# A change to a kernel

A Trainium2 kernel in raw Bass. Each change is traced through the code before it is run; then its result is given, and at the end why.

## The inputs

From the reference program:

~~~python
kernel_name = 'mk_cond_seq_d2_seqx_r2_78c132'
~~~

The reference program's inputs, by name, type and shape:

~~~text
x: float32 [4, 1024, 512]
cond_1024: float32 [4, 512]
L0_cond_ada_w: float32 [512, 3072]
L0_cond_ada_b: float32 [3072]
L0_cond_ssm_w1: float32 [512, 512]
L0_cond_ssm_b1: float32 [512]
L0_cond_ssm_w2: float32 [512, 512]
L0_cond_ssm_b2: float32 [512]
L0_cond_ff_w1: float32 [512, 1024]
L0_cond_ff_b1: float32 [1024]
L0_cond_ff_w2: float32 [1024, 512]
L0_cond_ff_b2: float32 [512]
L1_cond_ln_g: float32 [512]
L1_cond_ln_b: float32 [512]
L1_cond_Wg: float32 [512, 512]
L1_cond_bg: float32 [512]
L1_cond_Wb: float32 [512, 512]
L1_cond_bb: float32 [512]
L1_cond_Wqkv: float32 [1536, 512]
L1_cond_bqkv: float32 [1536]
L1_cond_Wp: float32 [512, 512]
L1_cond_bp: float32 [512]
L1_cond_W1: float32 [2048, 512]
L1_cond_b1: float32 [2048]
L1_cond_W2: float32 [512, 2048]
L1_cond_b2: float32 [512]
~~~

## The kernel

This version passes the check below. Parts that the changes do not touch are left out, as marked.

~~~python
from contextlib import ExitStack
import concourse.bass as bass
from concourse import mybir
P = 128
B, N, D = 4, 1024, 512
T = B * N
FF = 2 * D
H, HD = 16, 32
KT = D // P
FT = FF // P
CH = 512
NCH = T // CH
TT = CH // P
# ... lines 14 to 19 left out
A_RING = 4
# ... lines 21 to 48 left out
def early(nc, *specs):
    with ExitStack() as ctx:
        return [ctx.enter_context(nc.sbuf_tensor(*spec)) for spec in specs]
# ... lines 52 to 59 left out
def load_attended(eng, sh, s):
    for k in range(KT):
        eng.dma_start(sh.projection_a[s % A_RING][:, k].bitcast(F32),
                      sh.at_d[KT * (s // QH) + k, s % QH]).then_inc(sh.a_loaded[s % A_RING], 16)
def load_residual(eng, sh, s):
    eng.dma_start(sh.projection_x[s % A_RING], sh.x2_d[s * CH:(s + 1) * CH].rearrange("(t p) d -> p t d", p=P)).then_inc(sh.x_loaded[s % A_RING], 16)
def load_style(eng, sh, b):
    for i in range(2):
        eng.dma_start(sh.style[:, b % 2, i], sh.rows_d[2 + i, b].partition_broadcast(P)).then_inc(sh.st_loaded[b % 2], 16)
def project_chunk(pe, sh, s):
    a = sh.projection_a[s % A_RING]
    pe.wait_ge(sh.a_loaded[s % A_RING], 16 * KT * (s // A_RING + 1))
# ... lines 72 to 83 left out
def setup_stage(nc, sh, x_in, cond_t, ada_w, wg_t, wb_t, row_bias, lngb, colpack, neg_mask, ident_in, weights):
    with ExitStack() as ctx:
        def sb(name, shape, dt=F32):
            return ctx.enter_context(nc.sbuf_tensor(name, shape, dt))
        def sem(name):
            return ctx.enter_context(nc.semaphore(name))
        SLOTS = 4
        mod_w = sb("mod_w", [P, SLOTS, KT, D])
        cond = sb("cond", [P, KT, B])
        silu = sb("silu", [P, KT, B])
        rows = sb("rows", [B, 12, D])
        lngb4 = sb("lngb4", [B, 2, D])
        br_raw = sb("br_raw", [2, D])
        br_hi = sb("br_hi", [2, D], F32R)
        mask2 = sb("su_mask2", [2, 1])
        stats = sb("su_stats", [P, TT, 6])
        mv = sb("su_mv", [P, TT, 2])
        ve = sb("su_ve", [P, TT])
        rstd = sb("su_rstd", [P, TT])
# ... lines 103 to 124 left out
        block = ctx.enter_context(nc.Block())
        @block.sync
        def _(sp):
            for n in range(8):
                if n >= SLOTS:
                    sp.wait_ge(row_ps_ready, n - SLOTS + 1)
                row = ROW_ORDER[n]
                src = ada_w[:, row * D:(row + 1) * D] if row < 6 else (wg_t if row == GAMMA else wb_t)
                sp.dma_start(mod_w[:, n % SLOTS], src.rearrange("(k p) n -> p k n", p=P)).then_inc(mod_w_loaded[n % SLOTS], 16)
                if n in (4, 5):
                    sp.dma_start(raw_view(n - 4), weights[n - 4]).then_inc(raw_loaded[n - 4], 16)
        @block.scalar
        def _(act):
            act.dma_start(cond[:], cond_t).then_inc(cond_loaded, 16)
            act.dma_start(rows[:, 0:8, :], row_bias.partition_broadcast(B)).then_inc(consts_loaded, 16)
            act.dma_start(lngb4[:], lngb.partition_broadcast(B)).then_inc(consts_loaded, 16)
            act.dma_start(sh.cols[:], colpack).then_inc(consts_loaded, 16)
            act.dma_start(rows[:, BIAS_MSA:BIAS_MLP + 1, :], sh.biasrows_in[R_B2:R_FB2 + 1].partition_broadcast(B)).then_inc(consts_loaded, 16)
            act.dma_start(br_raw[:], sh.biasrows_in[R_BP].partition_broadcast(2)).then_inc(consts_loaded, 16)
            act.dma_start(mask2[:], neg_mask).then_inc(consts_loaded, 16)
            act.dma_start(sh.ident[:], ident_in).then_inc(consts_loaded, 16)
            act.dma_start(sh.xa[:], x_in[0:CH].rearrange("(t p) d -> p t d", p=P)).then_inc(x_loaded, 16)
            act.wait_ge(cond_loaded, 16)
            nc.scalar.activation(silu[:], cond[:], ACT.Silu).then_inc(silu_ready, 1)
            for n in range(2):
                act.wait_ge(raw_loaded[n], 16)
                nc.scalar.copy(sh.w0[:, HI, n, :], sh.w0_raw[:, LO, n, :]).then_inc(w_hi, 1)
        @block.tensor
        def _(pe):
            def turn_rows():
                pe.wait_ge(rows_ready, 6)
                pe.wait_ge(gb_step, 3)
                pe.wait_ge(consts_loaded, 7 * 16)
                for i, row in enumerate(TURNED):
                    for k in range(KT):
                        at = (i * KT + k) * B
                        last = pe.transpose(ps[0][:, at:at + B], rows[:, row, k * P:(k + 1) * P], sh.ident[0:B, 0:B])
                last.then_inc(turned_ready, 1)
            pe.wait_ge(cond_loaded, 16)
            for n, row in enumerate(ROW_ORDER):
                if n == 2:
                    pe.wait_ge(silu_ready, 1)
                if n == 7:
                    turn_rows()
                pe.wait_ge(mod_w_loaded[n % SLOTS], 16 * (n // SLOTS + 1))
                act_t = silu if row < 6 else cond
                for k in range(KT):
                    last = pe.matmul(ps[n][0:B, :], act_t[:, k, :], mod_w[:, n % SLOTS, k, :], start=k == 0, stop=k == KT - 1)
                last.then_inc(row_ps_ready, 1)
        @block.vector
        def _(dve):
# ... lines 176 to 186 left out
            for t in range(TT):
                dve.wait_ge(stats_ready, t + 1)
                nc.vector.bn_aggr(mv[:, t, :], stats[:, t, :]).then_inc(mv_ready, 1)
            dve.wait_ge(rstd_ready, 1)
            for t in range(TT):
                nc.vector.tensor_scalar(sh.xn1[:, t, :], sh.xa[:, t, :], mv[:, t, 0:1], rstd[:, t:t + 1],
# ... lines 193 to 213 left out
        @block.gpsimd
        def _(pool):
            nc.gpsimd.memset(sh.minus_half[:], -0.5)
            nc.gpsimd.memset(sh.eps[:, 0], L0_EPS)
            nc.gpsimd.memset(sh.eps[:, 1], L1_EPS).then_inc(ve_ready, 1)
            pool.wait_ge(mv_ready, TT)
            pool.wait_ge(ve_ready, 1)
            nc.gpsimd.tensor_tensor(ve[:], mv[:, :, 1], sh.eps[:, 0], ALU.add).then_inc(ve_ready, 1)
            pool.wait_ge(ve_ready, 2)
            nc.gpsimd.tensor_tensor(rstd[:], ve[:], sh.minus_half[:], ALU.pow).then_inc(rstd_ready, 1)
            pool.wait_ge(gb_step, 3)
            for row in SPREAD_ORDER:
                if row in ROW_ORDER:
                    pool.wait_ge(rows_ready, ROW_ORDER.index(row) + 1)
                elif row in (BIAS_MSA, BIAS_MLP):
                    pool.wait_ge(bias_gated, 1 if row == BIAS_MSA else 2)
                pool.dma_start(sh.rows_d[SPREAD.index(row)], rows[:, row, :]).then_inc(rows_stored, 16)
            pool.wait_ge(rows_stored, 16 * len(SPREAD))
            pool.wait_ge(mod_ready, 1)
            pool.wait_ge(xn_ready, TT)
            pool.wait_ge(w_lo, 2)
def l0_stage(nc, sh, x_in, weights, wqkv):
    with ExitStack() as ctx:
        def sb(name, shape, dt=F32):
            return ctx.enter_context(nc.sbuf_tensor(name, shape, dt))
        def sem(name):
            return ctx.enter_context(nc.semaphore(name))
        x = sh.xa
        x1 = sb("l0_x1", [P, 2, TT, D])
# ... lines 243 to 247 left out
        gate = sb("l0_gate", [P, 2, D])
        gated_bias = sb("l0_gated_bias", [P, 2, D])
        stats = sb("l0_stats", [P, 2, TT, 6])
        mv = sb("l0_mv", [P, 2, TT, 2])
        ve = sb("l0_ve", [P, 2, TT])
        rstd = sb("l0_rstd", [P, 2, TT])
# ... lines 254 to 284 left out
        fw2 = [sh.w0[:, a, 4:6, :].rearrange("p a (k n) -> p (a k) n", n=D) for a in (HI, LO)]
        x_v = x_in.rearrange("(s t p) d -> s p t d", s=NCH, p=P)
        x2_v = sh.x2_d.rearrange("(s t p) d -> s p t d", s=NCH, p=P)
# ... lines 288 to 296 left out
        block = ctx.enter_context(nc.Block())
        @block.sync
        def _(sp):
# ... lines 300 to 304 left out
            def step(s, parity, b_next, first, last):
# ... lines 306 to 310 left out
                if not first:
                    store(s - 1, 1 - parity)
                    if parity == 0 and not last:
                        load_gate(1, b_next)
            def store(s, slot):
                if isinstance(s, int) and s == NCH - 1:
                    for t in range(TT):
                        sp.wait_ge(x2_ready, TT * s + t + 1)
                        sp.dma_start(x2_v[s][:, t], x1[:, slot, t]).then_inc(x1_free, 16)
                    return
                sp.wait_ge(x2_ready, TT * (s + 1))
                sp.dma_start(x2_v[s], x1[:, slot]).then_inc(x1_free, 16)
# ... lines 323 to 333 left out
            step(NCH - 1, 1, None, False, True)
            sp.wait_ge(x1_ready, TT * NCH)
            sp.wait_ge(x1_free, 16 * NCH)
# ... lines 337 to 339 left out
            sp.wait_ge(f1_done, FT * NCH)
            load_qkv(2)
            store(NCH - 1, 1)
            sp.wait_ge(first_x2_loaded, 16)
            sp.wait_ge(x1_free, 16 * (NCH - 1 + TT + 2))
        @block.tensor
        def _(pe):
# ... lines 347 to 422 left out
            step(NCH - 1, 1, False, True)
            second_ff(NCH - 1, banks(0, 0), U_F1 - KT)
        @block.scalar
        def _(act):
# ... lines 427 to 457 left out
            step(NCH - 1, 1, B - 1, None, True)
            act.wait_ge(f1_done, FT * NCH)
# ... lines 460 to 462 left out
        @block.vector
        def _(dve):
# ... lines 465 to 468 left out
            def ln_stats(which, s, src):
# ... lines 470 to 472 left out
                for t in range(TT):
                    wait_apart(dve, sh.dve_passed, [(stats_ready[which], TT * s + t + 1)])
                    nc.vector.bn_aggr(mv[:, which, t, :], stats[:, which, t, :]).then_inc(mv_ready[which], 1)
            def ln_apply(which, s, src, dst=None):
                dst = xn[which] if dst is None else dst
                dve.wait_ge(rstd_ready[which], s + which)
                for t in range(TT):
                    if which == 1 and not (isinstance(s, int) and s == 0):
                        dve.wait_ge(turned[which], TT * (s - 1) + t + 1)
                    nc.vector.tensor_scalar(dst[:, t, :], src[:, t, :], mv[:, which, t, 0:1], rstd[:, which, t:t + 1],
# ... lines 483 to 524 left out
            step(NCH - 1, 1, B - 1, B - 1, False, True)
# ... lines 526 to 529 left out
            ln_stats(0, NCH, x)
            ln_apply(0, NCH, x, xn[1])
            second_residual(NCH - 1, 1, banks(0, 0), B - 1)
        @block.gpsimd
        def _(pool):
# ... lines 535 to 539 left out
            def inv_std(which, s, eps=0):
                s = s - (1 - which)
                pool.wait_ge(mv_ready[which], TT * (s + 1))
                nc.gpsimd.tensor_tensor(ve[:, which, :], mv[:, which, :, 1], sh.eps[:, eps], ALU.add).then_inc(ve_ready[which], 1)
                pool.wait_ge(ve_ready[which], s + 1)
                nc.gpsimd.tensor_tensor(rstd[:, which, :], ve[:, which, :], sh.minus_half[:], ALU.pow).then_inc(rstd_ready[which], 1)
# ... lines 546 to 578 left out
            step(NCH - 1, 1, B - 1, B - 1, True)
            add_gated_bias(1, NCH - 1, B - 1, x1[:, 1])
            inv_std(0, NCH, eps=1)
def qkv_stage(nc, sh):
    with ExitStack() as ctx:
        def sb(name, shape, dt=F32):
            return ctx.enter_context(nc.sbuf_tensor(name, shape, dt))
        def sem(name):
            return ctx.enter_context(nc.semaphore(name))
        NM = 2 * KT
        w = sh.w0[:, :, 0:3].rearrange("p a c (k n) -> p a c k n", k=KT)
        x = [sh.xa, sb("qk_x", [P, TT, D])]
# ... lines 591 to 594 left out
        v = sb("qk_v", [P, TT, D])
        bv = sb("qk_bv", [P, D])
        stats = sb("qk_stats", [P, TT, 6])
        mv = sb("qk_mv", [P, TT, 2])
        ve = sb("qk_ve", [P, TT])
        rstd = sb("qk_rstd", [P, TT])
# ... lines 601 to 613 left out
        x_v = sh.x2_d.rearrange("(s t p) d -> s p t d", s=NCH, p=P)
        block = ctx.enter_context(nc.Block())
        @block.sync
        def _(sp):
            def load_x(s, slot):
                sp.dma_start(x[slot][:], x_v[s]).then_inc(x_loaded[slot], 16)
            def step(b, half):
                s = 2 * b + half
                for m in range(NM):
                    sp.wait_ge(qk_lo, NM * s + m + 1)
                    dst = sh.qk_d[m // KT, :, KT * b + m % KT, :, half * CH:(half + 1) * CH]
                    sp.dma_start(dst.rearrange("h p n -> p h n"), qk[:, m].bitcast(F32)).then_inc(qk_free, 16)
            load_x(1, 1)
            with sp.Fori(0, B - 1) as b:
                for half in range(2):
                    sp.wait_ge(xn_ready, TT * (2 * b + half + 1))
                    load_x(2 * b + half + 2, half)
                    step(b, half)
            sp.wait_ge(qk_free, 16 * NM * 3)
            load_stack(sp, sh, sh.early_qs, sh.early_ks, 0, RING - 1)
            step(B - 1, 0)
            step(B - 1, 1)
            sp.wait_ge(qk_free, 16 * NM * (NCH + 1))
            sp.wait_ge(sh.stack_loaded[RING - 1], 16 * STACK_LOADS)
        @block.tensor
        def _(pe):
# ... lines 640 to 682 left out
            step(NCH - 1, 1, True)
        @block.scalar
        def _(act):
            def styled(s, b):
                for k in range(KT):
                    waits = [(turned, TT * (s + 1))]
                    if not (isinstance(s, int) and s == 0):
                        waits += [(gt_hi, KT * (s - 1) + k + 1), (gt_lo, KT * (s - 1) + k + 1)]
                    wait_apart(act, sh.act_passed, waits)
                    nc.scalar.activation(gt[:, k, :], ps[k][:], ACT.Identity,
                                         bias=sh.mod[:, 5, k, bass.ds(b, 1)],
                                         scale=sh.mod[:, 4, k, bass.ds(b, 1)]).then_inc(gt_full, 1)
            def step(s, b, b_next, half):
                for m in range(NM):
                    act.wait_ge(qk_done, NM * s + m + 1)
                    act.wait_ge(qk_free, 16 * NM * (s + 1))
                    nc.scalar.activation(qk[:, m, HI, :], ps[m][:], ACT.Identity,
                                         bias=sh.cols[:, C_BQ + m:C_BQ + m + 1]).then_inc(qk_hi, 1)
                if b_next is not None:
                    styled(s + 1, b_next)
                def store(t):
                    act.wait_ge(v_ready, TT * s + t + 1)
                    dst = sh.v_d[bass.ds(KT * b, KT), :, half * TT + t, :]
                    act.dma_start(dst.rearrange("g p f -> p g f"),
                                  v[:, t, :].rearrange("p (g f) -> p g f", g=KT)).then_inc(v_free, 16)
                for t in range(TT):
                    store(t)
            act.dma_start(bv[:], sh.biasrows_in[R_BV].partition_broadcast(P)).then_inc(bv_loaded, 16)
            styled(0, 0)
            step(0, 0, 0, 0)
            with act.Fori(0, B - 1) as b:
                step(2 * b + 1, b, b + 1, 1)
                step(2 * b + 2, b + 1, b + 1, 0)
            step(NCH - 1, B - 1, None, 1)
            act.wait_ge(v_free, 16 * TT * (NCH + 1))
        @block.vector
        def _(dve):
            def norm(s, slot, loads):
# ... lines 721 to 723 left out
                for t in range(TT):
                    wait_apart(dve, sh.dve_passed, [(stats_ready, TT * (s - 1) + t + 1)])
                    nc.vector.bn_aggr(mv[:, t, :], stats[:, t, :]).then_inc(mv_ready, 1)
                dve.wait_ge(rstd_ready, s)
                for t in range(TT):
                    dve.wait_ge(turned, TT * (s - 1) + t + 1)
                    nc.vector.tensor_scalar(xn[:, t, :], x[slot][:, t, :], mv[:, t, 0:1], rstd[:, t:t + 1],
# ... lines 731 to 751 left out
            nc.vector.memset(rstd[:], 0.0).then_inc(v_free, 16 * TT)
            nc.vector.memset(mv[:], 0.0).then_inc(x_loaded[0], 16)
# ... lines 754 to 762 left out
            step(NCH - 1, 1, None)
        @block.gpsimd
        def _(pool):
            def inv_std(s):
                pool.wait_ge(mv_ready, TT * s)
                nc.gpsimd.tensor_tensor(ve[:], mv[:, :, 1], sh.eps[:, 1], ALU.add).then_inc(ve_ready, 1)
                pool.wait_ge(ve_ready, s)
                nc.gpsimd.tensor_tensor(rstd[:], ve[:], sh.minus_half[:], ALU.pow).then_inc(rstd_ready, 1)
            def lo_parts(s, parity):
                for k in range(KT):
                    pool.wait_ge(gt_hi, KT * s + k + 1)
                    nc.gpsimd.tensor_tensor(nt[:, parity, LO, k, :], gt[:, k, :],
                                            nt[:, parity, HI, k, :].bitcast(F32), ALU.subtract).then_inc(gt_lo, 1)
            lo_parts(0, 0)
            inv_std(1)
            lo_parts(1, 1)
            with pool.Fori(1, B) as b:
                inv_std(2 * b)
                lo_parts(2 * b, 0)
                inv_std(2 * b + 1)
                lo_parts(2 * b + 1, 1)
def attention_stage(nc, sh, wp_t):
    with ExitStack() as ctx:
        def sb(name, shape, dt=F32):
            return ctx.enter_context(nc.sbuf_tensor(name, shape, dt))
        def sem(name):
            return ctx.enter_context(nc.semaphore(name))
# ... lines 790 to 800 left out
        x01, a23, a01, x23, sh.style = early(nc, *PROJECTION_TILES)
        sh.projection_a = [a01[:, 0], a01[:, 1], a23[:, 0], a23[:, 1]]
        sh.projection_x = [x01[:, 0], x01[:, 1], x23[:, 0], x23[:, 1]]
# ... lines 804 to 840 left out
        SOFTMAX_SCALE = float(D) ** -0.5
# ... lines 842 to 859 left out
        block = ctx.enter_context(nc.Block())
        @block.sync
        def _(sp):
# ... lines 863 to 896 left out
            def store(g, half):
                sp.wait_ge(out_ready, halves(g, half))
                sp.dma_start(sh.at_d[g, half], out[:, half].bitcast(F32)).then_inc(out_free[half], 16)
            def group(g, slot, nth=None, first=False, load=True, with_next=True):
                if not with_next:
# ... lines 902 to 907 left out
                    for b in range(2):
                        load_style(sp, sh, b)
# ... lines 910 to 912 left out
                if not first:
                    store(g - 1, 0)
                    spread_den(g - 1, 1)
                place_neg(g, slot, 1)
                if not first:
                    widen_rden(g - 1, 1)
                    store(g - 1, 1)
# ... lines 920 to 928 left out
            for half in range(QH):
                store(G - 1, half)
# ... lines 931 to 934 left out
        @block.tensor
        def _(pe):
# ... lines 937 to 1036 left out
        @block.scalar
        def _(act):
            def take_av(g, half):
                act.wait_ge(av_done, STEPS * g + KC * (half + 1))
                if not (isinstance(g, int) and g == 0):
                    act.wait_ge(out_hi, halves(g, half) - 2)
                nc.scalar.activation(av_sb[:, half], av_ps[:], ACT.Copy, scale=SOFTMAX_SCALE).then_inc(av_taken, 1)
            def take_den(g, half):
                act.wait_ge(den_done, KC // 2 * halves(g, half))
                if not (isinstance(g, int) and g == 0):
                    act.wait_ge(den_spread[half], 16 * g)
                nc.scalar.copy(den_sb[:, half], den_ps[:]).then_inc(den_taken, 1)
            def group(g, slot, nth=None, first=False, load=True, with_next=True):
                for i in range(STEPS):
                    if not (first and i < 4):
                        act.wait_ge(av_done, STEPS * g + i - 3)
                        act.wait_ge(pair_ready, PAIRS * g + (i - 4) // 2 + 1)
                    for j in range(HG):
                        act.wait_ge(et_done, HG * (STEPS * g + i) + j + 1)
                        nc.scalar.activation(probs[:, i % 4, j, :], et[j % 2][:], ACT.Exp).then_inc(exp_done, 1)
                        if j == 1 and i == KC:
                            take_av(g, 0)
                        if j == 1 and i == 0 and not first:
                            take_av(g - 1, 1)
                    if i == KC // 2 - 1 and not first:
                        take_den(g - 1, 1)
                    if i == KC + KC // 2 - 1:
                        take_den(g, 0)
            act.dma_start(wp_raw[:], wp_t.rearrange("(k p) n -> p k n", p=P)).then_inc(wp_loaded, 16)
            act.wait_ge(wp_loaded, 16)
            nc.scalar.copy(sh.wp[:, HI], wp_raw[:]).then_inc(wp_split, 1)
            groups(act, group)
            take_av(G - 1, 1)
            take_den(G - 1, 1)
        @block.vector
        def _(dve):
# ... lines 1073 to 1084 left out
                if not (isinstance(g, int) and g == 0):
                    dve.wait_ge(rden_stored[half], 16 * g)
                nc.vector.reciprocal(rden_c[:, half], den_c[:, half]).then_inc(rden_ready, 1)
            def group(g, slot, nth=None, first=False, load=True, with_next=True):
                for i in range(STEPS):
                    units = units_of_step(g, slot, i, with_next)
                    for unit in units[0:1]:
                        take_max(*unit)
                    if i == TURN[1]:
                        negate_max(g, 1)
                    if with_next and i == TURN[0]:
                        negate_max(g + 1, 0)
                    for unit in units[1:2]:
                        take_max(*unit)
                    if i == DEN_STEP + 2 and not first:
                        invert(g - 1, 1)
                    if i == KC + DEN_STEP + 2:
                        invert(g, 0)
            nc.vector.memset(ones_col[:], 1.0).then_inc(ones_col_ready, 1)
            nc.vector.memset(mrow[:], 0.0).then_inc(mrow_clear, 1)
            nc.vector.memset(neg_t[:], 0.0).then_inc(mrow_clear, 1)
            dve.wait_ge(mrow_clear, 2)
            dve.sem_inc(out_free[0], 16)
            dve.sem_inc(out_free[1], 16)
            for n in range(FIRST_UNITS):
                take_max(0, RING - 1, n // UNITS, n % UNITS, n)
                if n == UNITS + 1:
                    negate_max(0, 0)
            groups(dve, group)
            dve.wait_ge(den_taken, halves(G - 1, 1))
            dve.wait_ge(out_hi, halves(G - 1, 1) - 2)
            nc.vector.reciprocal(rden[:, 1], den_sb[:, 1]).then_inc(rden_ready, 1)
            dve.wait_ge(rden_ready, halves(G - 1, 1))
            dve.wait_ge(av_taken, halves(G - 1, 1))
            dve.wait_ge(out_ready, halves(G - 1, 1) - 2)
            dve.wait_ge(out_free[1], 16 * G)
            nc.vector.tensor_tensor(out[:, 1, HI], av_sb[:, 1], rden[:, 1], ALU.mult).then_inc(last_hi, 1)
            nc.vector.tensor_tensor(prod[:, 1], av_sb[:, 1], rden[:, 1], ALU.mult).then_inc(last_hi, 1)
            dve.wait_ge(last_hi, 2)
            dve.wait_ge(out_ready, halves(G - 1, 0))
            nc.vector.tensor_tensor(out[:, 1, LO], prod[:, 1], out[:, 1, HI].bitcast(F32), ALU.subtract).then_inc(out_ready, 1)
        @block.gpsimd
        def _(pool):
            def multiply(g, half):
                pool.wait_ge(av_taken, halves(g, half))
                pool.wait_ge(rden_loaded[half], 16 * HG * (g + 1))
                nc.gpsimd.tensor_tensor(prod[:, half], av_sb[:, half], rden[:, half], ALU.mult).then_inc(prod_ready, 1)
            def round_off(g, half):
                pool.wait_ge(out_free[half], 16 * (g + 1))
                nc.gpsimd.tensor_tensor(out[:, half, HI], av_sb[:, half], rden[:, half], ALU.mult).then_inc(out_hi, 1)
            def remain(g, half):
                pool.wait_ge(prod_ready, halves(g, half))
                pool.wait_ge(out_hi, halves(g, half))
                nc.gpsimd.tensor_tensor(out[:, half, LO], prod[:, half], out[:, half, HI].bitcast(F32), ALU.subtract).then_inc(out_ready, 1)
            def group(g, slot, nth=None, first=False, load=True, with_next=True):
                for pair in range(PAIRS if with_next else PAIRS - 1):
                    if not first:
                        if pair == 0:
                            round_off(g - 1, 0)
                        if pair == 1:
                            remain(g - 1, 0)
                        if pair == 3:
                            multiply(g - 1, 1)
                        if pair == 4:
                            round_off(g - 1, 1)
                        if pair == 5:
                            remain(g - 1, 1)
                    if pair == PAIRS - 1:
                        multiply(g, 0)
                    pool.wait_ge(exp_done, HG * (STEPS * g + 2 * pair + 2))
                    if not (first and pair < 2):
                        pool.wait_ge(den_done, PAIRS * g + pair - 1)
                    a = 2 * pair % 4
                    nc.gpsimd.tensor_tensor(psum2[:, pair % 2], probs[:, a], probs[:, a + 1], ALU.add).then_inc(pair_ready, 1)
            nc.gpsimd.memset(ks[96:98, 0:RING - 1].bitcast(F32), 1.0).then_inc(ones_ready, 1)
            pool.wait_ge(ones_ready, 1)
            pool.wait_ge(wp_split, 1)
            nc.gpsimd.tensor_tensor(sh.wp[:, LO], wp_raw[:], sh.wp[:, HI].bitcast(F32), ALU.subtract).then_inc(wp_lo, 1)
            pool.wait_ge(wp_lo, 1)
            groups(pool, group)
# ... lines 1165 to 1170 stand in the diff
def out_stage(nc, sh, y_out):
    with ExitStack() as ctx:
        def sb(name, shape, dt=F32):
            return ctx.enter_context(nc.sbuf_tensor(name, shape, dt))
        def sem(name):
            return ctx.enter_context(nc.semaphore(name))
# ... lines 1177 to 1183 stand in the diff
        rstd = sb("o_rstd", [P, 2, TT])
        x_loaded, st_loaded = sh.x_loaded, sh.st_loaded
        p_done, h1_ready = sh.p_done, sh.h1_ready
# ... lines 1187 to 1193 stand in the diff
        @block.sync
        def _(sp):
            def load_chunk(s):
                if s >= A_RING:
                    sp.wait_ge(p_done, TT * (s - A_RING + 1))
                if s == LAST - 1:
                    for half in range(QH):
                        sp.wait_ge(sh.out_free[half], 16 * (G + 1))
                load_attended(sp, sh, s)
# ... lines 1203 to 1226 stand in the diff
                project_chunk(pe, sh, s)
        @block.vector
        def _(dve):
            def add_residual(s, t):
                dve.wait_ge(p_done, TT * s + t + 1)
                nc.vector.tensor_tensor(h1[:, s % 2, t, :], sh.ps[4 * (s % 2) + t][:], sh.projection_x[s % A_RING][:, t, :], ALU.add).then_inc(h1_ready, 1)
                dve.wait_ge(h1_ready, TT * s + t + 1)
                nc.vector.bn_stats(stats[:, t, :], h1[:, s % 2, t, :]).then_inc(stats_ready, 1)
            def aggregate(s, t):
                dve.wait_ge(stats_ready, TT * s + t + 1)
# ... lines 1237 to 1253 stand in the diff
                for t in range(TT):
                    add_residual(s, t)
                    if s == LAST and t == TT - 1:
                        aggregate(s, t)
                    if s >= 1:
                        if t == 0:
                            output_ready(s - 1)
                        centre(s - 1, t)
                    if s < LAST or t < TT - 1:
                        aggregate(s, t)
                    if s >= 1:
# ... lines 1265 to 1271 stand in the diff
                finish(LAST, t)
        @block.gpsimd
        def _(pool):
            def inv_std(s):
                pool.wait_ge(mv_ready, TT * (s + 1))
                nc.gpsimd.tensor_tensor(ve[:], mv[:, s % 2, :, 1], sh.eps[:, 1], ALU.add).then_inc(ve_ready, 1)
                pool.wait_ge(ve_ready, s + 1)
                nc.gpsimd.tensor_tensor(rstd[:, s % 2], ve[:], sh.minus_half[:], ALU.pow).then_inc(rstd_ready, 1)
            def add_shift(s, t, after):
                pool.wait_ge(h1_ready, TT * s + t + 1)
                if after > 0:
                    pool.wait_ge(y_ready, after)
                nc.gpsimd.tensor_tensor(h1t[:, t, :], h1[:, s % 2, t, :], sh.style[:, s // 2 % 2, 1], ALU.add).then_inc(h1t_ready, 1)
            for s in range(LAST):
                inv_std(s)
                pool.wait_ge(st_loaded[s // 2 % 2], 32 * (s // 4 + 1))
                for t in range(TT):
                    add_shift(s, t, TT * s + t if s < LAST - 1 else TT * (s - 1) + t + 1)
            for t in range(TT):
                if t == TT - 1:
                    inv_std(LAST)
                add_shift(LAST, t, TT * (LAST - 1) + t + 1)
def build(nc, x, cond_t, ada_w, wg_t, wb_t, row_bias, lngb, colpack, biasrows, neg_mask, ident, w1, w2, fw1, fw2, wqkv, wp_t, y,
          stages=5):
    with ExitStack() as ctx:
        sh = Shared()
        def sb(name, shape, dt=F32):
            return ctx.enter_context(nc.sbuf_tensor(name, shape, dt))
        sh.psum = ctx.enter_context(nc.psum_tensor("banks", [P, 8, CH], F32))
        sh.ps = [sh.psum[:, i] for i in range(8)]
        sh.ident = sb("ident_sb", [P, P])
        sh.cols = sb("cols", [P, NCOL])
        sh.mod = sb("mod", [P, len(TURNED), KT, B])
        sh.ones2 = sb("ones2", [P, P], F32R)
        sh.bias_rows = sb("bias_rows", [P, D], F32R)
        sh.minus_half = sb("minus_half", [P, TT])
        sh.eps = sb("eps", [P, 2, TT])
        sh.act_passed, sh.dve_passed, sh.pe_passed, sh.sp_passed = (ctx.enter_context(nc.semaphore(f"{e}_passed")) for e in ("act", "dve", "pe", "sp"))
        sh.biasrows_in = biasrows
        sh.rows_d = nc.dram_tensor("rows_scratch", [len(SPREAD), B, D], F32, kind="Internal").ap()
        sh.x2_d = nc.dram_tensor("x2_scratch", [T, D], F32, kind="Internal").ap()
        sh.qk_d = nc.dram_tensor("qk_scratch", [2, 2, G, P, N], F32, kind="Internal").ap()
        sh.v_d = nc.dram_tensor("v_scratch", [G, P, KC, P], F32, kind="Internal").ap()
        sh.rden_d = nc.dram_tensor("rden_scratch", [QH, HG, CH], F32, kind="Internal").ap()
        sh.at_d = nc.dram_tensor("attn_scratch", [G, QH, P, 2, CH], F32, kind="Internal").ap()
        weights = [w1.rearrange("(k p) n -> p k n", p=P), w2.rearrange("(k p) n -> p k n", p=P)]
        weights += [fw1[256 * i:256 * (i + 1)].rearrange("(k p) n -> p k n", p=P) for i in range(2)]
        weights += [fw2[512 * i:512 * (i + 1)].rearrange("(k p) n -> p k n", p=P) for i in range(2)]
        sh.stack_loaded = [ctx.enter_context(nc.semaphore(f"stack_loaded{i}")) for i in range(RING)]
        sh.a_loaded, sh.x_loaded, sh.st_loaded = ([ctx.enter_context(nc.semaphore(f"o_{n}_loaded{i}")) for i in range(size)]
                                                  for n, size in (("a", A_RING), ("x", A_RING), ("st", 2)))
        sh.out_free = [ctx.enter_context(nc.semaphore(f"at_out_free{i}")) for i in range(QH)]
        sh.p_done, sh.h1_ready = (ctx.enter_context(nc.semaphore("o_" + n)) for n in ("p_done", "h1_ready"))
        sh.early_qs, sh.early_ks = early(nc, ("early_qs", [P, RING, QH, HG, CH], F32R), ("early_ks", [P, RING, HG, N], F32R))
        with ExitStack() as l0:
            with nc.sbuf_tensor("l0_weights_raw", [P, 2, 6, 2048], F32) as raw:
                sh.w0_raw = raw
            sh.w0 = l0.enter_context(nc.sbuf_tensor("l0_weights", [P, 2, 6, 2048], F32R))
            sh.xa = l0.enter_context(nc.sbuf_tensor("chunk_in", [P, TT, D], F32))
            sh.xn2 = l0.enter_context(nc.sbuf_tensor("tokens_normed", [P, TT, D], F32))
            with ExitStack() as first:
                with nc.sbuf_tensor("l0_nt_raw", [P, 2, TT, D], F32) as raw:
                    sh.xn1 = raw[:, LO]
                sh.nt = first.enter_context(nc.sbuf_tensor("l0_nt", [P, 2, KT, CH], F32R))
                setup_stage(nc, sh, x, cond_t, ada_w, wg_t, wb_t, row_bias, lngb, colpack, neg_mask, ident, weights)
                if stages >= 2:
                    l0_stage(nc, sh, x, weights, wqkv)
            if stages >= 3:
                qkv_stage(nc, sh)
        sh.wp = ctx.enter_context(nc.sbuf_tensor("wp", [P, 2, KT, D], F32R, side="right"))
        if stages >= 4:
            attention_stage(nc, sh, wp_t)
        if stages >= 5:
            out_stage(nc, sh, y)
def layout(i):
    import numpy as np
    a = {k: np.asarray(v) for k, v in i.items()}
    f = "L0_cond_", "L1_cond_"
    cols = lambda v: v.reshape(-1, P).T
    by_kind = a[f[1] + "Wqkv"].reshape(D, 3, D)
    b_kind = a[f[1] + "bqkv"].reshape(D, 3)
    out = {
        "x": a["x"].reshape(T, D),
# ... lines 1355 to 1358 left out
        "row_bias": np.concatenate([a[f[0] + "ada_b"].reshape(6, D), a[f[1] + "bg"][None], a[f[1] + "bb"][None]]),
# ... lines 1360 to 1372 left out
def kernel(**inputs):
# ... lines 1374 to 1378 left out
    y = nc.dram_tensor("y", (T, D), F32, kind="ExternalOutput").ap()
    build(nc, y=y, **args)
    got = run_bass_kernel_spmd(nc, [arrays], core_ids=[0])
    return got.results[0]["y"].reshape(B, N, D)
~~~

## The check

Each version is built for the chip and then run in the instruction-level simulator with its race detector on. The run must end, and the outputs must be finite and agree with the reference within bounds. A version can fail by a data race, a semaphore race, a deadlock, NaN or inf, wrong values, a read of memory that it has not written, or a refusal by the build. The simulator fills memory that was never written with NaN and refuses most reads of bytes that still belong to an earlier tile. The race detector takes semaphore waits and drains, with what follows from them, as order. Queue order serves between TensorE's matmuls and transposes, except in the row-tile case below; on another engine it does not order a compute instruction's write after an earlier compute instruction's read, whatever the distance. It also counts as data races, when nothing orders them, two engines on one PSUM bank and 32-partition quadrant, reads included; two matmuls from different row tiles of one tiling mode into one bank and quadrant; and two Pool instructions in which different Q7 cores both read or both write the same 16 partitions, the cores being counted from each operand's start partition. A wait on an engine's compute instruction covers its earlier compute instructions. Most reads of SBUF or PSUM bytes last written under another tensor's name are refused, padding included.

## Change 1, to the kernel above

~~~diff
--- before.py
+++ after.py
@@ -1165,6 +1165,7 @@
             multiply(G - 1, 0)
             round_off(G - 1, 0)
             remain(G - 1, 0)
+Z_RING = 4
 PROJECTION_TILES = (("o_x01", [P, 2, TT, D], F32), ("o_a23", [P, 2, KT, 2, CH], F32R), ("o_a01", [P, 2, KT, 2, CH], F32R),
                     ("o_x23", [P, 2, TT, D], F32), ("o_style", [P, 2, 2, D], F32))
 PROJECTION_WORDS = 2 * 2 * TT * D + 2 * 2 * KT * 2 * CH + 2 * 2 * D
@@ -1177,7 +1178,7 @@
         sb("o_tiles_place", [P, PROJECTION_WORDS])
         h1 = sb("o_h1", [P, 2, TT, D])
         h1t = sb("o_h1t", [P, TT, D])
-        z = sb("o_z", [P, 2, TT, D])
+        z = sb("o_z", [P, Z_RING, TT, D])
         stats = sb("o_stats", [P, TT, 6])
         mv = sb("o_mv", [P, 2, TT, 2])
         ve = sb("o_ve", [P, TT])
@@ -1187,7 +1188,7 @@
         stats_ready, mv_ready = sem("o_stats_ready"), sem("o_mv_ready")
         ve_ready, rstd_ready = sem("o_ve_ready"), sem("o_rstd_ready")
         centred, h1t_ready, y_ready = sem("o_centred"), sem("o_h1t_ready"), sem("o_y_ready")
-        z_free = [sem("o_z_free0"), sem("o_z_free1")]
+        z_free = [sem(f"o_z_free{i}") for i in range(Z_RING)]
         y_v = y_out.rearrange("(s t p) d -> s p t d", s=NCH, p=P)
         LAST = NCH - 1
         block = ctx.enter_context(nc.Block())
@@ -1203,24 +1204,22 @@
                 if s >= A_RING:
                     sp.wait_ge(h1_ready, TT * (s - A_RING + 1))
                 load_residual(sp, sh, s)
-            def store(s):
-                sp.wait_ge(y_ready, TT * (s + 1))
-                sp.dma_start(y_v[s], z[:, s % 2]).then_inc(z_free[s % 2], 16)
             for s in range(2, A_RING):
                 load_chunk(s)
+            for s in range(NCH - A_RING):
+                load_chunk(s + A_RING)
+                if s % 2 == 1:
+                    load_style(sp, sh, s // 2 + 2)
+        @block.scalar
+        def _(act):
             for s in range(LAST):
-                if s + A_RING < NCH:
-                    load_chunk(s + A_RING)
-                if s >= 1:
-                    store(s - 1)
-                if s % 2 == 0 and 2 <= s < NCH - 2:
-                    load_style(sp, sh, s // 2 + 1)
-            store(LAST - 1)
+                act.wait_ge(y_ready, TT * (s + 1))
+                act.dma_start(y_v[s], z[:, s % Z_RING]).then_inc(z_free[s % Z_RING], 16)
             for t in range(TT):
-                sp.wait_ge(y_ready, TT * LAST + t + 1)
-                sp.dma_start(y_v[LAST][:, t], z[:, LAST % 2, t]).then_inc(z_free[LAST % 2], 16)
-            sp.wait_ge(z_free[0], 16 * NCH // 2)
-            sp.wait_ge(z_free[1], 16 * (NCH // 2 - 1 + TT))
+                act.wait_ge(y_ready, TT * LAST + t + 1)
+                act.dma_start(y_v[LAST][:, t], z[:, LAST % Z_RING, t]).then_inc(z_free[LAST % Z_RING], 16)
+            for i in range(Z_RING):
+                act.wait_ge(z_free[i], 16 * (NCH // Z_RING + (TT - 1 if i == LAST % Z_RING else 0)))
         @block.tensor
         def _(pe):
             for s in range(1, NCH):
@@ -1237,17 +1236,17 @@
                 nc.vector.bn_aggr(mv[:, s % 2, t, :], stats[:, t, :]).then_inc(mv_ready, 1)
             def centre(s, t):
                 dve.wait_ge(mv_ready, TT * s + t + 1)
-                nc.vector.scalar_tensor_tensor(z[:, s % 2, t, :], h1[:, s % 2, t, :], mv[:, s % 2, t, 0:1],
+                nc.vector.scalar_tensor_tensor(z[:, s % Z_RING, t, :], h1[:, s % 2, t, :], mv[:, s % 2, t, 0:1],
                                                sh.style[:, s // 2 % 2, 0], ALU.subtract, ALU.mult).then_inc(centred, 1)
             def finish(s, t):
                 dve.wait_ge(centred, TT * s + t + 1)
                 dve.wait_ge(h1t_ready, TT * s + t + 1)
-                nc.vector.scalar_tensor_tensor(z[:, s % 2, t, :], z[:, s % 2, t, :], rstd[:, s % 2, t:t + 1], h1t[:, t, :],
+                nc.vector.scalar_tensor_tensor(z[:, s % Z_RING, t, :], z[:, s % Z_RING, t, :], rstd[:, s % 2, t:t + 1], h1t[:, t, :],
                                                ALU.mult, ALU.add).then_inc(y_ready, 1)
             def output_ready(s):
                 dve.wait_ge(st_loaded[s // 2 % 2], 32 * (s // 4 + 1))
-                if s >= 2:
-                    dve.wait_ge(z_free[s % 2], 16 * (s // 2))
+                if s >= Z_RING:
+                    dve.wait_ge(z_free[s % Z_RING], 16 * (s // Z_RING))
                 dve.wait_ge(rstd_ready, s + 1)
             for s in range(NCH):
                 dve.wait_ge(x_loaded[s % A_RING], 16 * (s // A_RING + 1))
@@ -1265,7 +1264,7 @@
                         finish(s - 1, t)
             for t in range(TT):
                 if t == 0:
-                    dve.wait_ge(z_free[LAST % 2], 16 * (LAST // 2))
+                    dve.wait_ge(z_free[LAST % Z_RING], 16 * (LAST // Z_RING))
                 centre(LAST, t)
             dve.wait_ge(rstd_ready, NCH)
             for t in range(TT):
~~~

### Trace

1. The hunks, in order.
   - A module constant `Z_RING = 4` is added.
   - `z` goes from 2 slots to 4.
   - `z_free` goes from 2 semaphores to 4.
   - In the sync block, `store` and its `y_ready` waits go. The loop becomes `for s in range(NCH - A_RING)` with `load_chunk(s + A_RING)`, and `load_style(sp, sh, s // 2 + 2)` at odd `s`.
   - A new scalar block does every store of `y` and the final `z_free` waits.
   - `centre` and `finish` index `z` by `s % Z_RING`.
   - `output_ready` waits on `z_free` only for `s >= Z_RING`.
   - The tail wait uses `LAST % Z_RING`.

2. Space. `z` goes from 2·4·512·4 = 16 KiB to 32 KiB per partition. The large tensors are the place holder (8192 + 16384 + 2048 = 26624 words, 104 KiB), `wp` 16 KiB, `h1` 16 KiB, `h1t` 8 KiB and `z` 32 KiB, which sum to 176 KiB. The other printed tensors add a few KiB. The Trainium skill gives about 208 KiB usable, so there is no space problem. The `early` reservations are closed when that helper returns.

3. First use of the new slots. Slots 2 and 3 are written by `centre(2, t)` and `centre(3, t)` under the name `z`. They are read by `finish` after `dve.wait_ge(centred, TT * s + t + 1)`, and by the store after `y_ready`. No byte is read before it is written.

4. Reuse of `z`. Chunk 4 writes slot 0 after `dve.wait_ge(z_free[0], 16)`, and the only earlier increment there is chunk 0's store. Chunk 6 waits for `z_free[2] >= 16`, from chunk 2. Chunk 7 at the tail waits for `z_free[3] >= 16 * (7 // 4)` = 16, from chunk 3. Its own four stores come later, so only one increment can meet that wait. Full DMA increments are used, so the slots are safe.

5. Final counts on the scalar queue. `NCH // Z_RING` is 2, so slots 0, 1 and 2 expect 32: two stores each. Slot 3 expects 16·(2 + 3) = 80: 16 from chunk 3 and 64 from the four pieces of chunk 7. The counts match. Issuing plain copies from ACT is legal.

6. Does the scalar store follow its data? The store of chunk s waits `y_ready >= 4(s + 1)`, and `finish` increments `y_ready` once per tile in order on one engine. The wait covers all four tiles.

7. Waits removed from sync. The old body at s = 2 ran `load_chunk(6)`, `store(1)`, then `load_style(2)`. `store(1)` held sync at `y_ready >= 8`, meaning chunk 1 was finished. At s = 4, `store(3)` held it at `y_ready >= 16` before `load_style(3)`. Both waits now sit on the scalar queue, and nothing signals sync from there. Two things may have depended on them: the chunk loads and the style loads.

8. Chunk loads. `load_chunk(4)` to `load_chunk(7)` reuse the `projection_a` slots after `p_done >= 4, 8, 12, 16` and the `projection_x` slots after `h1_ready >= 4, 8, 12, 16`. Those are exactly the reads of chunks 0 to 3. `load_chunk(6)` keeps its `out_free` waits, and chunk 7 is issued after them. These loads need no `y_ready`.

9. Style loads. `load_style(eng, sh, b)` contains only `dma_start` into `sh.style[:, b % 2, i]` with an increment of `st_loaded[b % 2]`; it has no wait. `load_style(2)` writes slot 0. The readers of slot 0 are `centre(s, t)`, through `sh.style[:, s // 2 % 2, 0]`, and `add_shift`, through index 1, for s = 0 and s = 1. Is every such read ordered before the write?

10. The new sync run. At s = 0, `load_chunk(4)` waits for `p_done >= 4` and `h1_ready >= 4`. At s = 1, `load_chunk(5)` waits for `p_done >= 8` and `h1_ready >= 8`, issues the residual load, and then `load_style(sp, sh, 2)` follows at once. The strongest fact known to sync is that `add_residual(1, 3)` has incremented `h1_ready` to 8.

11. The vector engine at that point. In its s = 1 trip, each t runs `add_residual(1, t)` and then `centre(0, t)`. `centre(0, 3)` therefore comes after the eighth `h1_ready` increment. `centre(1, 0)` to `centre(1, 3)` lie in the s = 2 trip, behind `add_residual(2, t)`. All five read `sh.style[:, 0, 0]` with nothing making sync wait for them.

12. The Pool engine. `add_shift(1, t)` reads `sh.style[:, 0, 1]` after `h1_ready`, and for chunk 1 also after `y_ready >= 4 + t`. Sync sees none of this before writing the same bytes.

13. Might another wait close it? `output_ready(1)` waits `st_loaded[0] >= 32`, which the first style load already satisfied, so it does not fence the reads from the second load. The `out_free` wait of `load_chunk(6)` comes after `load_style(2)` on sync. The Trainium skill gives the completion semaphore as the order a DMA has; a read on another engine's queue does not hold it back.

14. The second instance. At s = 3, `load_chunk(7)` waits for `h1_ready >= 16`, then `load_style(3)` writes slot 1. `centre(2, 3)`, all of `centre(3, t)` and `add_shift(3, t)` still read slot 1. It has the same shape.

15. Could a semaphore race come first? The second load's increments on `st_loaded[0]` follow `h1_ready >= 8`. That follows `output_ready(0)`, which saw 32, so the first two increments alone meet every wait for 32. The waits for 64 need all four. No such race appears.

16. Weighing. The ring of four `z` slots, the store counts and the chunk loads hold up. The style reload lost its only guard against the readers of chunks 1 and 3. The style DMA write and the vector and Pool reads of `sh.style` are unordered on every schedule. Wrong values may follow if the bytes land early, but the forecast is that the detector reports a data race on the style tile.

Verdict before the run: it fails with a data race (chance of passing: 4 in 100).

### Result

The version failed with a data race.

~~~text
RaceCondition: Single-core race (core 0)
WRITE(o_style) without proper synchronization with prior op READ(o_style) which is DVE instruction #1380, but this WRITE is only synchronized with DVE instructions through #1378. The current op is SDMA packets on HWDGE queue of SP (qSPDynamicHW) engines 0,1,2,3,4,5,6,7,8,9,10,11,12,13,14,15 (#599 on engine 0).
Prior Instruction I-13627 : DVE TensorScalarPtr wait:S[o_mv_ready]>=4 out=[dt.float32@o_z_set+1536:[[8192, 128], [1, 512]]] in=[dt.float32@o_h1_set+1536:[[4096, 128], [1, 512]], dt.float32@o_mv_set+6:[[16, 128], [1, 1]], dt.float32@o_style_set:[[2048, 128], [1, 512]]] op0=AluOpType.subtract reverse0=False op1=AluOpType.mult reverse1=False apply_transpose=False is_tensor_scalar_addr=False is_scalar_tensor_tensor=True is_tensor_tensor_scan=False negate_second_output=False  update:S[o_centred]++1
Current Instruction I-13114 :  SP DMACopy out=[dt.float32@o_style_set:[[2048, 128], [1, 512]]] in=[dt.float32@rows_scratch_set+5120:[[0, 128], [1, 512]]] queue=qSPDynamicHW mode=Copy oob_is_err=True cce_op=AluOpType.bypass single_packet=False ant_dge_precooked=True  update:S[o_st_loaded0]+=16
~~~

## Trying a fix

Steps 10 and 11 found it: the late read, DVE #1380, is `centre(0, 3)` (`o_mv_ready` >= 4, tile offset 1536); sync's order ends at #1378. The write is `load_style(2)`. Before each style load, sync needs `y_ready >= TT * (s + 1)`, covering step 14's reload too.

~~~diff
--- before.py
+++ after.py
@@ -1210,4 +1210,5 @@
                 load_chunk(s + A_RING)
                 if s % 2 == 1:
+                    sp.wait_ge(y_ready, TT * (s + 1))
                     load_style(sp, sh, s // 2 + 2)
         @block.scalar
~~~

`finish(s, t)` waits on `centred` and `h1t_ready`, so counts 8 and 16 cover every vector and Pool read of the slot. No cycle appears: `finish(1, 3)` needs chunks up to 2, `finish(3, 3)` up to 4, all requested earlier on sync. The `st_loaded` counts are unchanged. The remaining risk is that the larger `z` lies over attention bytes still being stored, which the early failure could have hidden; the left-out placement makes this uncertain but unlikely. Chance of passing: 88 in 100.

The patched version passed the check.

The pass confirms that `y_ready` at 8 and 16 orders both style reloads, and for the check it settles the forecast's doubt about where the larger `z` lies; the patched version was not run on a chip. It cures the fault. The try says that sync needs `y_ready`; that wait is enough, but waits for `centred` and `h1t_ready` at 8 and 16 would order the same reads. It gives up an overlap: `load_chunk(6)` is issued only after `finish(1, 3)`, where the kernel before the change asked for `y_ready >= 4` ahead of it. The scalar stores and four slots stay.

## Why change 1 failed

The rule, from the check's terms, is that a DMA write must be ordered, by semaphore waits or drains and what follows from them, after other engines' earlier reads of the same bytes. The kernel before the change had it by way of the stores: `store(1)` waited for `y_ready >= 8` and `store(3)` for `y_ready >= 16`, each on the same queue ahead of the style load.

A chip could be harmed too (not run). `centre(1, t)` still needs batch 0's style and runs only in the s = 2 trip. The Trainium skill, in "Trainium Architecture — The Big Picture", has the engines run in parallel and synchronise only through semaphores; sync waits on none that covers these reads, so batch 2's rows may land first.

The trace in hindsight. Step 10 decided it, with step 11 placing the reported read after the last event that sync knows of. Steps 7 and 9 found the lost `y_ready` guard and the bare DMA. Step 12 leaves out one reader, `add_shift(0, 3)`: it is uncovered as well, since at `h1_ready >= 8` the last wait on `add_shift` known to be met is that of `finish(0, 2)`, for `h1t_ready >= 3`. Step 14 leaves out `add_shift(2, 3)` in the same way. Step 16 is loose: it names only the readers of chunks 1 and 3, though `centre` and `add_shift` on the last tile of chunks 0 and 2 lost the guard too, and it calls the vector and Pool reads unordered, though those of the first three tiles of chunks 0 and 2 stay ordered before the write. The second instance in step 14 was not reached by the failing run; the patched version closes it by `y_ready >= 16`. That version keeps the four-slot `z` and the store counts and passes, which bears out steps 2 to 6 for the check. The semaphore argument of step 15 rests on the code: the second load's increments come after the two that every wait for 32 counts.

To carry over. When stores, or other instructions with waits, move to another queue, list what is left behind that relied on those waits, and check that each load overwriting a reused buffer is still ordered, by its own wait or through others, after the last read on every engine.
